# A change to a kernel

A Trainium2 kernel in raw Bass. Each change is traced through the code before it is run; then its result is given, and at the end why.

## The inputs

The reference program's inputs, by name, type and shape:

~~~text
L0_attn_x: float32 [1, 2048, 128]
L0_attn_Wq: float32 [128, 128]
L0_attn_Wk: float32 [128, 128]
L0_attn_Wv: float32 [128, 128]
L0_attn_Wqkv: float32 [384, 128]
L0_attn_bqkv: float32 [384]
L0_attn_Wop: float32 [32, 128]
L0_attn_W2: float32 [1, 32]
L0_attn_b2: float32 [1]
L0_ffn_Wqkv: float32 [6, 128, 3072]
L0_ffn_q_scale: float32 [6, 64]
L0_ffn_k_scale: float32 [6, 64]
L0_ffn_Wo: float32 [6, 1024, 128]
L0_ffn_ln_g: float32 [6, 128]
L0_ffn_ln_b: float32 [6, 128]
L0_ffn_W1: float32 [6, 128, 682]
L0_ffn_b1: float32 [6, 682]
L0_ffn_W2: float32 [6, 341, 128]
L0_ffn_b2: float32 [6, 128]
~~~

## The kernel

This version passes the check below. Parts that the changes do not touch are left out, as marked.

~~~python
from contextlib import ExitStack
import concourse.bass as bass
from concourse import mybir
F32 = mybir.dt.float32
I32 = mybir.dt.int32
BF16 = mybir.dt.bfloat16
ALU = mybir.AluOpType
ACT = mybir.ActivationFunctionType
AX = mybir.AxisListType.X
P = 128
L = 2048
D = 128
HALF = D // 2
TILES = L // P
DEPTH = 6
HEADS = 16
DH = 64
PAIRS = HEADS // 2
INNER = HEADS * DH
WIN = 32
WINS = P // WIN
SLOTS = 2 * WIN
HID = int(D * 4 * 2 / 3)
HCH = (HID + P - 1) // P
CHUNK = [min(P, HID - c * P) for c in range(HCH)]
UNITS = DEPTH * TILES
DUOS = UNITS // 2
W2T = 2 * P
PAD = WIN
EPS = 1e-5
QK_SCALE = 8.0
NEG = -1e30
MAGIC = float(0x5F3759DF - (1 << 22) - (1 << 31))
FOLD_STEP = 9
LN_PARTS = ((0, 0, 16), (1, 0, 12), (1, 12, 16), (2, 0, 4), (2, 4, 8), (2, 8, 12), (2, 12, 16))
STEPS = UNITS + 7
GH = 4
GD = D // GH
LEARNED = 32
WINDOWS = (32.0, 64.0, 128.0, 256.0)
BIG = 1e18
class Step:
    def __init__(self, s, block):
        self.s, self.block = s, block
    def on(self, lag):
        return 0 <= self.s - lag < UNITS
    def unit(self, lag):
        return self.s - lag
    def tiles(self, u):
        return self.block * UNITS + min(max(u + 1, 0), UNITS)
    def duo_on(self, lag):
        return (self.s - lag) % 2 == 0 and 0 <= (self.s - lag) // 2 < DUOS
    def duo(self, lag):
        return (self.s - lag) // 2
    def duos(self, d):
        return self.block * DUOS + min(max(d + 1, 0), DUOS)
    def roots(self, s):
        full = self.block * (UNITS + 3)
        return full + (max(s + 1, 0) if s < UNITS else UNITS + min((s - UNITS) // 2 + 1, 3))
def folded_at(st):
    if st.block or not st.on(0):
        return None
    u = st.unit(0)
    if 1 <= u <= 4:
        return 0, u - 1
    layer, phase = u // TILES + 1, u % TILES - FOLD_STEP
    return (layer, phase) if layer < DEPTH and 0 <= phase < 4 else None
def duo_col(d):
    return PAD + d % (TILES // 2) * W2T
def duo_layer(d):
    return d // (TILES // 2)
def wait(eng, sem, value):
    if value > 0:
        eng.wait_ge(sem, value)
def steps(block, body):
    for s in range(STEPS):
        body(Step(s, block))
def build(nc, x, fWqkv, fqs, fks, fWo, fg, fb, fW1, fb1, fW2, fb2,
          aWqT, aWqkvT, abqkT, abv, aWopT, aW2T, ab2,
          c_rope, c_decay, c_mask, c_ident, c_dist, out):
    vo_scr = nc.dram_tensor("vo_scr", (DEPTH, P, HEADS * D), F32, kind="Internal").ap()
    w1_scr = nc.dram_tensor("w1_scr", (DEPTH, P, 2 * HID), F32, kind="Internal").ap()
    ctx = ExitStack()
    with ctx:
        def sb(name, shape, dt=F32):
            return ctx.enter_context(nc.sbuf_tensor(name, shape, dt))
        def sem(name):
            return ctx.enter_context(nc.semaphore(name))
        x_res = sb("x_res", [P, TILES, D])
# ... lines 90 to 93 left out
        ident = sb("ident", [P, P])
# ... lines 95 to 103 left out
        w_qk = sb("w_qk", [P, 2, 2 * INNER])
        w_vo = sb("w_vo", [P, 2, HEADS, D])
# ... lines 106 to 110 left out
        ARENA = 30400
        arena = sb("arena", [P, ARENA])
        used = [0]
        def carve(n):
            a = arena[:, used[0]:used[0] + n]
            used[0] += n
            assert used[0] <= ARENA, used[0]
            return a
# ... lines 119 to 144 left out
        table = [carve(4 * DH) for _ in range(3)]
        f_wv, f_wo, f_wvt = carve(INNER), carve(INNER), carve(INNER)
        used[0] = stage0
        ln_scratch = carve(TILES * D)
        mask_in = hid.rearrange("p c t -> p (c t)")[:, 0:4 * SLOTS].rearrange("p (e t k) -> p e t k", e=2, t=2)
        used[0] = 0
        g_q = carve(L)
        g_k = carve(L)
        g_v = carve(L).rearrange("p (t d) -> p t d", d=D)
        g_dist = carve(L)
        g_s = [[carve(L) for _ in range(2)] for _ in range(2)]
        g_pt = [carve(L) for _ in range(GH)]
        g_mask = [carve(L) for _ in range(2)]
        g_relu, g_in = g_pt[0], g_pt[1]
        g_xt, g_h = g_s[0][0], g_s[0][1][:, 0:512]
        g_w = carve(D + 3 * D + LEARNED + 1)
        g_w2 = carve(GH)
        g_bqk = carve(2)
        g_bv = carve(D)
        g_b2 = carve(1)
        g_thr = carve(TILES * GH).rearrange("p (t h) -> p t h", h=GH)
        g_dx = carve(TILES)
        g_mx = carve(2 * 2 * 4).rearrange("p (b e c) -> p b e c", b=2, e=2)
        g_nm = carve(2 * 2).rearrange("p (b e) -> p b e", b=2)
        g_sum = carve(GH * 2)
        g_rs = carve(GH * 2)
        g_ot = carve(P)
        G_UNITS = TILES * GH // 2
        g_chunks, g_groups = [], []
# ... lines 174 to 181 left out
        def ln_tile(n, t):
            if n == 2:
                c0 = (3 - t // 4) * 512 + t % 4 * D
                return g_dist[:, c0:c0 + D]
            return (ln_scratch, ln_between)[n][:, t * D:(t + 1) * D]
        A = ctx.enter_context(nc.psum_tensor("ps_a", [P, 1024], F32))
        TT = ctx.enter_context(nc.psum_tensor("ps_t", [P, 1024], F32))
        T = [TT[:, n * 512:(n + 1) * 512] for n in range(2)]
        S = ctx.enter_context(nc.psum_tensor("ps_s", [P, 1024], F32))
        H = [ctx.enter_context(nc.psum_tensor(f"ps_h{n}", [P, 512], F32)) for n in range(2)]
        def s_bank(k, e):
            return (A, S)[k % 2][:, e * 512:e * 512 + 512]
        def start_bank(g):
            return (T[0], T[1], S[:, 0:512], S[:, 512:1024])[g]
        def post_banks(g):
            return ((T[0], T[1]), (A[:, 0:512], A[:, 512:1024]), (T[0], T[1]), (S[:, 0:512], S[:, 512:1024]))[g]
        def ln_bank(n, g):
            return (A[:, 0:512], A[:, 512:1024], T[0], T[1])[g] if n == 1 else start_bank(g)
        (const_in, gain_in, late_in, id_in, x_in, w0_in, w1_in, w_in, g_win, zero_done, misc_done, cast_done, out_done) = map(
            sem, "const_in gain_in late_in id_in x_in w0_in w1_in w_in g_win zero_done misc_done cast_done out_done".split())
        start_lo, start_hi = map(sem, "start_lo start_hi".split())
        (ln_stats, ln_mv, ln_rstd, ln_norm, ln_ps, ln_lo) = map(
            sem, "ln_stats ln_mv ln_rstd ln_norm ln_ps ln_lo".split())
        post_ps, post_add, stream_in = map(sem, "post_ps post_add stream_in".split())
        fold_in, wvt_ps, wvt_sb, vo_ps, vo_sb, bias_ps, bias_sb, w1g_done, fold_out0, fold_out1 = map(
            sem, "fold_in wvt_ps wvt_sb vo_ps vo_sb bias_ps bias_sb w1g_done fold_out0 fold_out1".split())
        fold_out = (fold_out0, fold_out1)
# ... lines 209 to 217 left out
        (mix_ps, y1_ps, res1, cen_ps, var_done, xn_done, xnt_ps, xnt_sb, h_ps, gelu_done, hid_done, y2_ps, res2) = map(
            sem, "mix_ps y1_ps res1 cen_ps var_done xn_done xnt_ps xnt_sb h_ps gelu_done hid_done y2_ps res2".split())
# ... lines 220 to 223 left out
        g_sps, g_msk, g_smx, g_nmx, g_exp = map(sem, "g_sps g_msk g_smx g_nmx g_exp".split())
        g_tps, g_pt_sb, g_ops, g_otsb, g_ops2, g_rsd, g_upd = map(
            sem, "g_tps g_pt_sb g_ops g_otsb g_ops2 g_rsd g_upd".split())
        CONST_DMAS, GAIN_DMAS, LATE_DMAS = 6, 7, 15
        G_DMAS = 7 + GH
        def weights_in(block, layer):
            return 16 * 2 * layer if block == 0 else 16 * (2 * (DEPTH - 1) + 8 + 4 * max(layer - 1, 0))
        block = ctx.enter_context(nc.Block())
        @block.sync
        def _(sp):
# ... lines 234 to 236 left out
            def load_fold(layer):
                sp.dma_start(f_wv, fWqkv[layer][:, 2 * INNER:3 * INNER]).then_inc(fold_in, 16)
                sp.dma_start(f_wo.rearrange("p (c n) -> p c n", c=PAIRS),
                             fWo[layer].rearrange("(c p) n -> p c n", p=P)).then_inc(fold_in, 16)
            def load_w1(layer):
                sp.dma_start(w_1[:, layer % 2, :], fW1[layer]).then_inc(w1_in, 16)
            def load_w2(layer, landed):
                sp.dma_start(w_2[:, layer % 2, :].rearrange("p (c n) -> p c n", c=HCH), fW2[layer]).then_inc(landed, 16)
            def load_qk(layer):
                sp.dma_start(w_qk[:, layer % 2, :], fWqkv[layer][:, 0:2 * INNER]).then_inc(w_in, 16)
                load_w2(layer, w_in)
            def load_folded(layer):
                sp.dma_start(w_vo[:, layer % 2].rearrange("p h n -> p (h n)"), vo_scr[layer]).then_inc(w_in, 16)
                sp.dma_start(w_1[:, layer % 2, :], w1_scr[layer]).then_inc(w_in, 16)
            def load_gain(l0, l1, landed):
                gain = qk_gain[:].rearrange("p l (a h d) -> p l a h d", a=4, h=2)
                for a, src in ((0, fqs), (2, fks)):
                    row = src.rearrange("l (h d) -> l h d", h=2)
                    sp.dma_start(qk_gain[:, l0:l1, a * DH:(a + 1) * DH], src[l0:l1].partition_broadcast(P))\
                      .then_inc(landed, 16)
                    for h in range(2):
                        sp.dma_start(gain[:, l0:l1, a + 1, h, :], row[l0:l1, 1 - h, :].partition_broadcast(P))\
                          .then_inc(landed, 16)
            sp.dma_start(ident[:], c_ident).then_inc(id_in, 16)
            sp.dma_start(w_qk[:, 0, :], fWqkv[0][:, 0:2 * INNER]).then_inc(w0_in, 16)
            sp.dma_start(rope[:, 0:4, :], c_rope[:, 0:4, :]).then_inc(gain_in, 16)
            load_gain(0, 1, gain_in)
# ... lines 264 to 279 left out
            for layer in range(DEPTH):
                if layer >= 1:
                    sp.wait_ge(vo_ps, 2 * layer)
                    load_fold(layer)
                    if layer >= 2:
                        sp.wait_ge(y2_ps, (layer - 1) * TILES // 2)
                        sp.wait_ge(fold_out[layer % 2], 32 * (layer // 2))
                    load_w1(layer)
                    load_qk(layer)
                sp.wait_ge(vo_sb, 2 * layer + 2)
                sp.wait_ge(w1g_done, layer + 1)
                sp.dma_start(vo_scr[layer], w_vo[:, layer % 2].rearrange("p h n -> p (h n)"))\
                  .then_inc(fold_out[layer % 2], 16)
                sp.dma_start(w1_scr[layer], w_1[:, layer % 2, :]).then_inc(fold_out[layer % 2], 16)
            for n in range(2):
                sp.wait_ge(fold_out[n], 32 * DEPTH // 2)
            sp.wait_ge(red_k, UNITS)
            sp.wait_ge(add_k, UNITS)
            for dst, src in ((g_dist, c_dist), (g_w[:, 0:D], aWqT), (g_w[:, D:4 * D], aWqkvT),
                             (g_w[:, 4 * D:4 * D + LEARNED], aWopT),
                             *((g_w[g * LEARNED:(g + 1) * LEARNED, 4 * D + LEARNED:4 * D + LEARNED + 1], aW2T)
                               for g in range(GH)),
                             (g_bqk, abqkT), (g_bv, abv.partition_broadcast(P)), (g_b2, ab2.partition_broadcast(P))):
                sp.dma_start(dst, src).then_inc(g_win, 16)
            load_qk(0)
            load_folded(0)
            sp.wait_ge(y2_ps, DUOS)
            load_qk(1)
            load_folded(1)
            for layer in range(2, DEPTH):
                sp.wait_ge(y2_ps, DUOS + (layer - 1) * TILES // 2)
                load_qk(layer)
                load_folded(layer)
            for g in range(4):
                sp.wait_ge(post_add, 4 + g + 1)
                sp.dma_start(out[0].rearrange("(t p) d -> p t d", p=P)[:, 4 * g:4 * g + 4, :],
                             x_res[:, 4 * g:4 * g + 4, :]).then_inc(out_done, 16)
            sp.wait_ge(out_done, 4 * 16)
        @block.gpsimd
        def _(pool):
            pool.memset(half_pow[:], -0.5).then_inc(misc_done, 1)
            def layer_norm_rstd(part):
                n, t0, t1 = LN_PARTS[part]
                pool.wait_ge(ln_mv, part + 1)
                pool.tensor_scalar(rstd[:, t0:t1], mv[:, t0:t1, 1], EPS, None, ALU.add).then_inc(ln_rstd, 1)
                pool.wait_ge(ln_rstd, 2 * part + 1)
                pool.tensor_tensor(rstd[:, t0:t1], rstd[:, t0:t1], half_pow[:, t0:t1], ALU.pow).then_inc(ln_rstd, 1)
            def make_table(st, u):
                wait(pool, t1_k, st.tiles(u - 3))
                wait(pool, sw_k, st.tiles(u - 3))
                if st.block == 0 and u == 4:
                    pool.wait_ge(late_in, 16 * LATE_DMAS)
                pool.tensor_tensor(table[u % 3], rope[:, u % TILES, :], qk_gain[:, u // TILES, :], ALU.mult)\
                    .then_inc(table_ready, 1)
            def body(st):
                def swap_halves(u, n, raw_s, sw_s):
                    tab = table[u % 3][:, (2 * n + 1) * DH:(2 * n + 2) * DH]
                    pool.wait_ge(table_ready, st.tiles(u))
                    pool.wait_ge(raw_s, st.tiles(u))
                    pool.tensor_tensor(swapped.rearrange("p (c d) -> p c d", d=DH),
                                       raw[n].rearrange("p (c d) -> p c d", d=DH),
                                       tab.unsqueeze(1).to_broadcast([P, HEADS, DH]), ALU.mult).then_inc(sw_s, 1)
                def add_swapped(u, n, sw_s, t1_s, add_s):
                    r = rot[n][u % 2]
                    pool.wait_ge(sw_s, st.tiles(u))
                    pool.wait_ge(t1_s, st.tiles(u))
                    pool.tensor_tensor(r, r, swapped, ALU.add).then_inc(add_s, 1)
                def normalise(u, n, add_s, rot_s):
                    r = rot[n][u % 2].rearrange("p (h d) -> p h d", d=DH)
                    pool.wait_ge(add_s, st.tiles(u))
                    pool.wait_ge(root_done, st.roots(u))
                    pool.tensor_tensor(r, r, rn[u % 2][:, n * HEADS:(n + 1) * HEADS].unsqueeze(2)
                                       .to_broadcast([P, HEADS, DH]), ALU.mult).then_inc(rot_s, 1)
                u = st.unit(0)
                if st.on(0):
# ... lines 355 to 364 left out
            def zero_blocks():
                pool.memset(arena[:, 0:zeroed], 0.0).then_inc(zero_done, 1)
# ... lines 367 to 374 left out
            for part in range(1, 7):
                layer_norm_rstd(part)
            pool.wait_ge(g_upd, TILES)
            zero_blocks()
            for u in range(2):
# ... lines 380 to 382 left out
        def _(dve):
            def layer_norm_stats(part):
                n, t0, t1 = LN_PARTS[part]
                for t in range(t0, t1):
                    last = dve.bn_stats(stats[:, t, :], x_res[:, t, :])
                last.then_inc(ln_stats, 1)
                dve.wait_ge(ln_stats, part + 1)
                for t in range(t0, t1):
                    last = dve.bn_aggr(mv[:, t, :], stats[:, t, :])
                last.then_inc(ln_mv, 1)
            def layer_norm(part):
                n, t0, t1 = LN_PARTS[part]
                dve.wait_ge(ln_rstd, 2 * part + 2)
                dve.wait_ge(ln_mv, part + 1)
                for t in range(t0, t1):
                    done = dve.tensor_scalar(ln_tile(n, t), x_res[:, t, :], mv[:, t, 0:1],
                                             rstd[:, t:t + 1], ALU.subtract, ALU.mult)
                    if t % 4 == 3:
                        done.then_inc(ln_norm, 1)
            def post(n, g):
                dve.wait_ge(post_ps, 4 * n + g + 1)
                for h, bank in enumerate(post_banks(g)):
                    dst = x_res[:, 4 * g:4 * g + 4, h * HALF:(h + 1) * HALF]
                    last = dve.scalar_tensor_tensor(dst, bank[:, 0:4 * HALF].rearrange("p (t d) -> p t d", t=4),
                                                    0.5, dst, ALU.mult, ALU.add)
                last.then_inc(post_add, 1)
            root_steps = [0]
            def roots(st):
# ... lines 411 to 414 left out
                def chained(op):
                    op.then_inc(root_step, 1)
                    root_steps[0] += 1
                    dve.wait_ge(root_step, root_steps[0])
# ... lines 419 to 439 left out
                chained(dve.tensor_tensor(t, r, u, ALU.mult))
                dve.scalar_tensor_tensor(dst, t, 1.875, y, ALU.add, ALU.mult).then_inc(root_done, 1)
            def body(st):
                s3 = S[:].rearrange("p (h k) -> p h k", k=SLOTS)
                def first_part(u, n, raw_s, turned, t1_s):
                    tab = table[u % 3][:, 2 * n * DH:(2 * n + 1) * DH]
                    dve.wait_ge(raw_s, st.tiles(u))
                    dve.wait_ge(table_ready, st.tiles(u))
                    wait(dve, turned, 2 * st.tiles(u - 2))
                    dve.tensor_tensor(rot[n][u % 2].rearrange("p (h d) -> p h d", d=DH),
                                      A[:].rearrange("p (h d) -> p h d", d=DH),
                                      tab.unsqueeze(1).to_broadcast([P, HEADS, DH]), ALU.mult).then_inc(t1_s, 1)
                def sums(u, n, sq_s, red_s):
                    dve.wait_ge(sq_s, st.tiles(u))
                    dve.tensor_reduce(ss[:, n * HEADS:(n + 1) * HEADS], square[n].rearrange("p (h d) -> p h d", d=DH),
                                      AX, ALU.add).then_inc(red_s, 1)
                def hidden(d, c):
                    k = CHUNK[c]
                    dve.wait_ge(gelu_done, HCH * st.duos(d - 1) + c + 1)
                    wait(dve, y2_ps, st.duos(d - 1))
                    dve.scalar_tensor_tensor(hid[0:k, c, :], H[0][0:k, 0:W2T], b1[0:k, duo_layer(d), c, 0:1],
                                             gelu[0:k, c, :], ALU.add, ALU.mult).then_inc(hid_done, 1)
# ... lines 462 to 469 left out
                if st.on(2):
                    v = u - 2
                    dve.wait_ge(scores_ps, st.tiles(v))
                    dve.tensor_reduce(smax, s3, AX, ALU.max).then_inc(max_done, 1)
                if even and st.duo_on(6):
                    d = st.duo(6)
# ... lines 476 to 478 left out
                    dve.tensor_tensor(lo, H[1][0:HALF, 0:W2T], lo, ALU.add)
                    dve.tensor_tensor(hi, H[1][HALF:P, 0:W2T], hi, ALU.add).then_inc(res1, 1)
                if st.on(2):
                    dve.wait_ge(max_done, st.tiles(v))
# ... lines 483 to 491 left out
                if st.on(2):
                    dve.wait_ge(exp_done, st.tiles(v))
                    dve.tensor_reduce(ssum, s3, AX, ALU.add).then_inc(sum_done, 1)
                    dve.wait_ge(sum_done, st.tiles(v))
                    dve.reciprocal(rsum, ssum).then_inc(rsum_done, 1)
# ... lines 497 to 517 left out
                if even and st.duo_on(8):
                    d = st.duo(8)
                    c0, b = duo_col(d), duo_layer(d)
                    dve.wait_ge(y2_ps, st.duos(d))
                    lo, hi = stream[0:HALF, c0:c0 + W2T], stream[HALF:P, c0 + 1:c0 + 1 + W2T]
                    dve.scalar_tensor_tensor(lo, H[0][0:HALF, W2T:2 * W2T], b2_col[0:HALF, b:b + 1], lo,
                                             ALU.add, ALU.add)
                    dve.scalar_tensor_tensor(hi, H[0][HALF:P, W2T:2 * W2T], b2_col[HALF:P, b:b + 1], hi,
                                             ALU.add, ALU.add).then_inc(res2, 1)
            def start(n, blk):
                for g in range(4):
                    c0 = PAD + g * 512
                    dve.wait_ge(ln_ps, 4 * n + g + 1)
                    dve.tensor_copy(stream[HALF:P, c0 + 1:c0 + 513], start_bank(g)[HALF:P, :]).then_inc(start_hi, 1)
            def fold_bias(layer):
                if layer == 0:
                    dve.wait_ge(late_in, 16 * LATE_DMAS)
                dve.wait_ge(bias_ps, layer + 1)
                hb = TT[:, 0:HCH * 2].rearrange("p (c e) -> p c e", c=HCH)
                dve.tensor_tensor(b1[:, layer, 0:2, :], hb[:, 0:2, :], b1_in[:, layer, 0:2, :], ALU.add)
                dve.tensor_tensor(b1[0:CHUNK[2], layer, 2, :], hb[0:CHUNK[2], 2, :], b1_in[0:CHUNK[2], layer, 2, :],
                                  ALU.add).then_inc(bias_sb, 1)
            def fold_gain(layer):
                dve.wait_ge(bias_ps, layer + 1)
                dve.tensor_scalar(w_1[:, layer % 2, :], w_1[:, layer % 2, :], ln_g[:, layer:layer + 1], None,
                                  ALU.mult).then_inc(w1g_done, 1)
            dve.memset(stream[:, 0:PAD], 0.0)
            dve.memset(stream[HALF:P, PAD:PAD + 1], 0.0).then_inc(stream_in, 1)
# ... lines 546 to 552 left out
            dve.tensor_scalar(center[:], ident[:], -1.0 / D, None, ALU.add)
            dve.tensor_copy(ident_b[:], ident[:]).then_inc(cast_done, 1)
            steps(0, body)
            post(0, 3)
# ... lines 557 to 562 left out
            dve.wait_ge(g_win, 16 * G_DMAS)
            dve.tensor_reduce(g_w2, ident[:].rearrange("p (g k) -> p g k", g=GH), AX, ALU.add).then_inc(g_w2_done, 1)
            dve.wait_ge(g_w2_done, 1)
            dve.tensor_scalar(g_w2, g_w2, g_w[:, 4 * D + LEARNED:4 * D + LEARNED + 1], None, ALU.mult)\
               .then_inc(g_w2_done, 1)
            def keys_and_values(g):
                cols = slice(g * 512, (g + 1) * 512)
                dve.wait_ge(g_k_ps, g + 1)
                dve.tensor_scalar(g_k[:, cols], (S[:, 512:1024], T[1])[g % 2], g_bqk[:, 1:2], None, ALU.add)\
                   .then_inc(g_k_sb, 1)
            def values(g):
                dve.wait_ge(g_v_ps, g + 1)
                dve.tensor_tensor(g_v[:, 4 * g:4 * g + 4, :],
                                  A[:, g % 2 * 512:g % 2 * 512 + 512].rearrange("p (t d) -> p t d", d=D),
                                  g_bv.unsqueeze(1).to_broadcast([P, 4, D]), ALU.add).then_inc(g_v_sb, 1)
            for g in range(4):
                dve.wait_ge(g_qin_sb, g + 1)
# ... lines 580 to 586 left out
               .then_inc(g_zc, 1)
            keys_and_values(2)
            dve.wait_ge(g_zc, 2)
            dve.tensor_scalar(g_dx, g_dx, 1.0, None, ALU.add).then_inc(g_zc, 1)
            dve.wait_ge(g_zc, 3)
            dve.reciprocal(g_dx, g_dx).then_inc(g_zc, 1)
            dve.wait_ge(g_zc, 4)
            for h in range(GH):
                last = dve.tensor_scalar(g_thr[:, :, h], g_dx, float(L), WINDOWS[h], ALU.mult, ALU.add)
            last.then_inc(g_thr_done, 1)
            dve.wait_ge(g_thr_done, 1)
            keys_and_values(3)
            def mask_rows(n):
                t, keys = n // 2, L - n // 2 * P
                for e in range(2):
                    h = n % 2 * 2 + e
                    dve.tensor_scalar(g_mask[e][:, 0:keys], g_dist[:, 0:keys], g_thr[:, t, h:h + 1], -BIG,
                                      ALU.is_gt, ALU.mult).then_inc(g_msk, 1)
            def masked_scores(n):
                b = n % 2
                dve.wait_ge(g_msk, 2 * n + 2)
                if n >= 2:
                    dve.wait_ge(g_tps, g_groups[n - 2][-1][0] + 1)
                for k, c, w in g_chunks[n]:
                    for e in range(2):
                        cols = slice(c * 512, c * 512 + w)
                        dve.wait_ge(g_sps, 2 * k + e + 1)
                        dve.tensor_tensor_reduce(g_s[b][e][:, cols], s_bank(k, e)[:, 0:w], g_mask[e][:, cols],
                                                 2.0 / float(L) ** 0.5, -3.0e38, ALU.add, ALU.max,
                                                 g_mx[:, b, e, c:c + 1]).then_inc(g_smx, 1)
                dve.wait_ge(g_smx, 2 * g_chunks[n][-1][0] + 2)
                dve.tensor_reduce(g_nm[:, b, :], g_mx[:, b, :, 0:len(g_chunks[n])], AX, ALU.max, negate=True)\
                   .then_inc(g_nmx, 1)
            def update(t):
                dve.wait_ge(g_ops2, t + 1)
                b = t % 2
                dve.reciprocal(g_rs[:, GH * b:GH * b + GH], g_sum[:, GH * b:GH * b + GH]).then_inc(g_rsd, 1)
                dve.wait_ge(g_rsd, t + 1)
                for h in range(GH):
                    c = slice(h * GD, (h + 1) * GD)
                    last = dve.scalar_tensor_tensor(x_res[:, t, c], H[1][:, h * GD:(h + 1) * GD],
                                                    g_rs[:, GH * b + h:GH * b + h + 1], x_res[:, t, c],
                                                    ALU.mult, ALU.add)
                last.then_inc(g_upd, 1)
                if t % 4 == 1 and t > 4:
                    layer_norm(2 + t // 4)
                if t % 4 == 3:
                    dve.wait_ge(g_upd, t + 1)
                    layer_norm_stats(3 + t // 4)
            mask_rows(0)
            for g in range(4):
                values(g)
            for n in range(G_UNITS + 4):
                if n < G_UNITS:
                    masked_scores(n)
                if n + 1 < G_UNITS:
                    mask_rows(n + 1)
                if n >= 4 and n % 2 == 0:
                    update((n - 4) // 2)
            layer_norm(6)
            start(2, 1)
            steps(1, body)
            post(1, 3)
        @block.scalar
        def _(act):
            def body(st):
                def hidden(d, c):
                    k = CHUNK[c]
                    act.wait_ge(h_ps, HCH * st.duos(d - 1) + c + 1)
                    wait(act, hid_done, HCH * st.duos(d - 1))
                    act.activation(gelu[0:k, c, :], H[0][0:k, W2T:2 * W2T], ACT.Gelu,
                                   bias=b1[0:k, duo_layer(d), c, 1:2]).then_inc(gelu_done, 1)
                def keep_raw(u, n, proj_s, sw_s, sq_s, raw_s):
                    act.wait_ge(proj_s, st.tiles(u))
                    wait(act, sw_s, st.tiles(u - 1))
                    wait(act, sq_s, st.tiles(u - 1))
                    dst = raw[n].rearrange("p (c h d) -> p c h d", h=2, d=DH // 2)
                    src = A[:].rearrange("p (c h d) -> p c h d", h=2, d=DH // 2)
                    for h in range(2):
                        last = act.activation(dst[:, :, h, :], src[:, :, 1 - h, :], ACT.Copy)
                    last.then_inc(raw_s, 1)
                def squared(u, n, raw_s, red_s, sq_s):
                    wait(act, red_s, st.tiles(u - 1))
                    act.wait_ge(raw_s, st.tiles(u))
                    act.activation(square[n], raw[n], ACT.Square).then_inc(sq_s, 1)
                def queries(v, n):
                    act.wait_ge(qt_ps, 2 * st.tiles(v) - 1 + n)
                    wait(act, scores_ps, st.tiles(v - 1))
                    act.activation(q_t[:, n * 512:(n + 1) * 512], T[n], ACT.Copy).then_inc(qt_sb, 1)
                u, even = st.unit(0), st.s % 2 == 0
                if not even and st.duo_on(7):
# ... lines 678 to 696 left out
                if not even and st.duo_on(7):
                    d = st.duo(7)
                    act.wait_ge(xnt_ps, st.duos(d))
                    wait(act, h_ps, HCH * st.duos(d - 1))
                    act.activation(xn_t, H[0][:, 0:W2T], ACT.Copy).then_inc(xnt_sb, 1)
                if st.on(1):
                    queries(u - 1, 0)
# ... lines 704 to 717 left out
                if st.on(1):
# ... lines 719 to 722 left out
                    for n in range(2):
                        act.wait_ge(kt_ps, 2 * st.tiles(v) - 1 + n)
                        act.activation(k_t[v % 2][:, 4 * n:4 * n + 4, WIN:WIN + P],
                                       T[n].rearrange("p (c t) -> p c t", c=4), ACT.Copy).then_inc(kt_sb, 1)
                if st.on(0):
                    squared(u, 1, raw_k, red_k, sq_k)
# ... lines 729 to 735 left out
                if st.on(2):
# ... lines 737 to 745 left out
                    act.activation(here[:, 0:2], A[:].rearrange("p (w h t) -> p w h t", w=2, t=WIN),
                                   ACT.Copy).then_inc(mean_a, 1)
                    act.activation(here[:, 2:4], TT[:].rearrange("p (w h t) -> p w h t", w=2, t=WIN),
                                   ACT.Copy).then_inc(mean_t, 1)
            def fold(layer, phase):
                if phase == 0:
                    act.wait_ge(wvt_ps, layer + 1)
                    wait(act, vo_ps, 2 * layer)
                    act.activation(f_wvt, TT[:], ACT.Copy).then_inc(wvt_sb, 1)
                elif phase < 3:
                    here = w_vo[:, layer % 2].rearrange("p (e c) n -> p e c n", e=2)
                    half = PAIRS // 2
                    act.wait_ge(vo_ps, 2 * layer + phase)
                    wait(act, fold_out[layer % 2], 32 * (layer // 2))
                    wait(act, y1_ps, (layer - 1) * TILES // 2)
                    act.activation(here[:, :, (phase - 1) * half:phase * half, :],
                                   TT[:].rearrange("p (e c n) -> p e c n", e=2, n=D), ACT.Copy).then_inc(vo_sb, 1)
            def start(n, blk):
                for g in range(4):
                    c0 = PAD + g * 512
                    act.wait_ge(ln_ps, 4 * n + g + 1)
                    act.activation(stream[0:HALF, c0:c0 + 512], start_bank(g)[0:HALF, :], ACT.Copy).then_inc(start_lo, 1)
            start(0, 0)
            steps(0, body)
            def turned(g):
                act.wait_ge(ln_ps, 4 + g + 1)
                act.activation(g_xt[:, g * 512:(g + 1) * 512], ln_bank(1, g), ACT.Copy).then_inc(ln_lo, 1)
            def query_input(g):
                act.wait_ge(g_qin, g + 1)
                act.activation(g_in[:, g * 512:(g + 1) * 512], A[:, g % 2 * 512:g % 2 * 512 + 512], ACT.Copy)\
                   .then_inc(g_qin_sb, 1)
# ... lines 777 to 784 left out
            def queries(g):
                act.wait_ge(g_q_ps, g + 1)
                act.activation(g_q[:, g * 512:(g + 1) * 512], (S[:, 0:512], T[0])[g % 2], ACT.Identity,
                               bias=g_bqk[:, 0:1]).then_inc(g_q_sb, 1)
            queries(0)
            queries(1)
            act.wait_ge(g_hps, 1)
            act.activation(g_h, H[1][:], ACT.Copy).then_inc(g_hsb, 1)
            queries(2)
            act.wait_ge(g_zc, 1)
            act.activation(g_dx, g_dx, ACT.Exp, scale=-1.0).then_inc(g_zc, 1)
            queries(3)
            for n in range(G_UNITS + 2):
                if n >= 3 and n % 2 == 1:
                    t = (n - 3) // 2
                    act.wait_ge(g_ops, t + 1)
                    wait(act, g_ops2, t)
                    act.activation(g_ot, H[0][:, 0:P], ACT.Copy).then_inc(g_otsb, 1)
                if 1 <= n <= G_UNITS:
                    t, pair = (n - 1) // 2, (n - 1) % 2
                    wait(act, g_ops, t)
                    for gidx, e, c, w in g_groups[n - 1]:
                        act.wait_ge(g_tps, gidx + 1)
                        act.activation(g_pt[2 * pair + e][:, c * 512:c * 512 + w], T[gidx % 2][:, 0:w], ACT.Copy)\
                           .then_inc(g_pt_sb, 1)
                if n < G_UNITS:
                    t = n // 2
                    act.wait_ge(g_nmx, n + 1)
                    if t >= 2:
                        act.wait_ge(g_rsd, t - 1)
                    for e in range(2):
                        h = n % 2 * 2 + e
                        row = g_s[n % 2][e][:, 0:L - t * P]
                        act.activation(row, row, ACT.Exp, bias=g_nm[:, n % 2, e:e + 1],
                                       accum_out=g_sum[:, GH * (t % 2) + h:GH * (t % 2) + h + 1]).then_inc(g_exp, 1)
            start(2, 1)
            steps(1, body)
        @block.tensor
        def _(pe):
            def ln_transposes(n, g):
                pe.wait_ge(ln_norm, 4 * n + g + 1)
                for k in range(4):
                    last = pe.transpose(ln_bank(n, g)[:, k * P:(k + 1) * P], ln_tile(n, 4 * g + k), ident[:])
                last.then_inc(ln_ps, 1)
            def post(n, g):
                pe.wait_ge(res2, n * DUOS + DUOS - TILES // 2 + 2 * g + 2)
                if g == 0:
                    pe.wait_ge(mean_t, (n + 1) * UNITS)
# ... lines 833 to 869 left out
            def fold_read(layer, phase):
                if phase == 0:
                    pe.wait_ge(wvt_sb, layer + 1)
                elif phase < 3:
                    pe.wait_ge(vo_sb, 2 * layer + phase)
                else:
                    pe.wait_ge(bias_sb, layer + 1)
            def body(st):
                def transposes(src, s):
                    for n in range(2):
                        for c in range(4 * n, 4 * n + 4):
                            last = pe.transpose(T[n][:, c % 4 * P:(c % 4 + 1) * P], src[:, c * P:(c + 1) * P], ident[:])
                        last.then_inc(s, 1)
                def project(u, part, sem_out):
                    c0 = PAD + u % TILES * P
                    for n in range(2):
                        off = part * INNER + n * 512
                        last = pe.matmul(A[:, n * 512:(n + 1) * 512], stream[:, c0:c0 + P],
                                         w_qk[:, u // TILES % 2, off:off + 512], start=True, stop=True)
                    last.then_inc(sem_out, 1)
                def means(v):
                    src = prob_t.rearrange("p (h k t) -> p k h t", h=HEADS, k=2)
                    for k in range(2):
                        for w in range(WINS):
                            r = slice(w * WIN, (w + 1) * WIN)
                            dst = (A, TT)[w // 2][:, w % 2 * 512:(w % 2 + 1) * 512]
                            last = pe.matmul(dst, x_win[v % 3][r, k, :], src[r, k], start=(k == 0), stop=(k == 1))
                    last.then_inc(mean_ps, 1)
                def mixed(d, heads):
                    for h in heads:
                        last = pe.matmul(H[1][:, 0:W2T], w_vo[:, duo_layer(d) % 2, h, :],
                                         g_t[d % 2][:, h].rearrange("p j t -> p (j t)"),
                                         start=(h == 0), stop=(h == HEADS - 1))
                    return last
                def hidden(d, c):
                    k = CHUNK[c]
                    if c:
                        pe.wait_ge(hid_done, HCH * st.duos(d - 1) + c)
                    for e in range(2):
                        off = e * HID + c * P
                        last = pe.matmul(H[0][0:k, e * W2T:(e + 1) * W2T], w_1[:, duo_layer(d) % 2, off:off + k],
                                         xn_t, start=True, stop=True)
                    last.then_inc(h_ps, 1)
# ... lines 913 to 994 left out
                if even and st.duo_on(8):
# ... lines 996 to 1000 left out
                    for c in range(HCH):
                        last = pe.matmul(H[0][:, W2T:2 * W2T], w_2[0:CHUNK[c], duo_layer(d) % 2, c * D:(c + 1) * D],
                                         hid[0:CHUNK[c], c, :], start=(c == 0), stop=(c == HCH - 1))
                    last.then_inc(y2_ps, 1)
                if st.on(0):
                    wait(pe, prob_done, st.tiles(u - 2))
# ... lines 1007 to 1068 left out
            for g in range(4):
# ... lines 1070 to 1073 left out
                pe.matmul(A[:, (g % 2) * 512:(g % 2) * 512 + 512], g_w[:, 0:D], g_xt[:, g * 512:(g + 1) * 512],
                          start=True, stop=True).then_inc(g_qin, 1)
            def queries_keys(g):
                cols = slice(g * 512, (g + 1) * 512)
                pe.wait_ge(g_qin_sb, g + 1)
                wait(pe, g_q_sb, g - 1)
                pe.matmul((S[:, 0:512], T[0])[g % 2], g_w[:, D:2 * D], g_in[:, cols], start=True, stop=True)\
                  .then_inc(g_q_ps, 1)
                wait(pe, g_k_sb, g - 1)
                pe.matmul((S[:, 512:1024], T[1])[g % 2], g_w[:, 2 * D:3 * D], g_in[:, cols], start=True, stop=True)\
                  .then_inc(g_k_ps, 1)
            def values(g):
                wait(pe, g_qin_sb, 4)
                wait(pe, g_v_sb, g - 1)
                for k in range(4):
                    t = 4 * g + k
                    last = pe.matmul(A[:, g % 2 * 512 + k * D:g % 2 * 512 + (k + 1) * D], g_in[:, t * P:(t + 1) * P],
                                     g_w[:, 3 * D:4 * D], start=True, stop=True)
                last.then_inc(g_v_ps, 1)
# ... lines 1093 to 1110 left out
            pe.wait_ge(g_v_sb, 4)
            def scores(n, chunk):
                k, c, w = chunk
                t = n // 2
                wait(pe, g_smx, 2 * (k - 1))
                for e in range(2):
                    h = n % 2 * 2 + e
                    r = slice(h * GD, (h + 1) * GD)
                    pe.matmul(s_bank(k, e)[:, 0:w], g_q[r, t * P:(t + 1) * P],
                              g_k[r, t * P + c * 512:t * P + c * 512 + w], start=True, stop=True).then_inc(g_sps, 1)
            def transpose_group(n, group):
                gidx, e, c, w = group
                pe.wait_ge(g_exp, 2 * n + e + 1)
                wait(pe, g_pt_sb, gidx - 1)
                for k in range(w // P):
                    last = pe.transpose(T[gidx % 2][:, k * P:(k + 1) * P],
                                        g_s[n % 2][e][:, c * 512 + k * P:c * 512 + (k + 1) * P], ident[:])
                last.then_inc(g_tps, 1)
            def attend(t):
                pe.wait_ge(g_pt_sb, g_groups[2 * t + 1][-1][0] + 1)
                pe.wait_ge(g_zc, 1)
                wait(pe, g_otsb, t)
                for k in range(TILES - t):
                    for h in range(GH):
                        c = slice(h * GD, (h + 1) * GD)
                        last = pe.matmul(H[0][c, 0:P], g_v[:, t + k, c], g_pt[h][:, k * P:(k + 1) * P],
                                         start=(k == 0), stop=(k == TILES - t - 1), skip_group_check=True)
                last.then_inc(g_ops, 1)
            for n in range(G_UNITS + 4):
                chunks = g_chunks[n] if n < G_UNITS else []
                groups = g_groups[n - 1] if 1 <= n <= G_UNITS else []
                for i in range(max(len(chunks), (len(groups) + 1) // 2, 1)):
                    if i < len(chunks):
                        scores(n, chunks[i])
                    if i == 0 and n >= 3 and n % 2 == 1 and (n - 3) // 2 < TILES:
                        attend((n - 3) // 2)
                    if i == 0 and n >= 4 and n % 2 == 0:
                        t = (n - 4) // 2
                        pe.wait_ge(g_otsb, t + 1)
                        wait(pe, g_upd, t)
                        pe.transpose(H[1][:, 0:P], g_ot, ident[:]).then_inc(g_ops2, 1)
                    for group in groups[2 * i:2 * i + 2]:
                        transpose_group(n - 1, group)
            pe.wait_ge(g_pt_sb, g_groups[-1][-1][0] + 1)
            pe.wait_ge(g_smx, 2 * g_chunks[-1][-1][0] + 2)
            for g in range(4):
                ln_transposes(2, g)
            pe.wait_ge(zero_done, 2)
            steps(1, body)
            post(1, 3)
def constants():
    import numpy as np
    half = np.arange(0, DH, 2, dtype=np.float32)
    inv_freq = (1.0 / np.power(np.float32(10000.0), half / np.float32(DH))).astype(np.float32)
    t = np.arange(L, dtype=np.float32)
    angle = (t[:, None] * inv_freq[None, :]).astype(np.float64)
# ... lines 1167 to 1173 left out
    decay = np.tile(base ** (P // (WIN // 2)), 4).astype(np.float32)[:, None]
# ... lines 1175 to 1182 left out
def kernel(**inputs):
# ... lines 1184 to 1200 left out
    args = {k: nc.dram_tensor(k, v.shape, mybir.dt.from_np(v.dtype), kind="ExternalInput").ap()
            for k, v in arrays.items()}
    out = nc.dram_tensor("out", (1, L, D), F32, kind="ExternalOutput").ap()
# ... lines 1204 to 1207 left out
~~~

## The check

Each version is built for the chip and then run in the instruction-level simulator with its race detector on. The run must end, and the outputs must be finite and agree with the reference within bounds. A version can fail by a data race, a semaphore race, a deadlock, NaN or inf, wrong values, a read of memory that it has not written, or a refusal by the build. The simulator fills memory that was never written with NaN and refuses most reads of bytes that still belong to an earlier tile. The race detector takes semaphore waits and drains, with what follows from them, as order. Queue order serves between TensorE's matmuls and transposes, except in the row-tile case below; on another engine it does not order a compute instruction's write after an earlier compute instruction's read, whatever the distance. It also counts as data races, when nothing orders them, two engines on one PSUM bank and 32-partition quadrant, reads included; two matmuls from different row tiles of one tiling mode into one bank and quadrant; and two Pool instructions in which different Q7 cores both read or both write the same 16 partitions, the cores being counted from each operand's start partition. A wait on an engine's compute instruction covers its earlier compute instructions. Most reads of SBUF or PSUM bytes last written under another tensor's name are refused, padding included.

## Change 1, to the kernel above

~~~diff
--- before.py
+++ after.py
@@ -154,7 +154,8 @@
         g_dist = carve(L)
         g_s = [[carve(L) for _ in range(2)] for _ in range(2)]
         g_pt = [carve(L) for _ in range(GH)]
-        g_mask = [carve(L) for _ in range(2)]
+        g_mask = [[carve(L) for _ in range(2)],
+                  [w_vo[:, 1].rearrange("p h n -> p (h n)"), w_qk[:, 1, :]]]
         g_relu, g_in = g_pt[0], g_pt[1]
         g_xt, g_h = g_s[0][0], g_s[0][1][:, 0:512]
         g_w = carve(D + 3 * D + LEARNED + 1)
@@ -191,6 +192,8 @@
         H = [ctx.enter_context(nc.psum_tensor(f"ps_h{n}", [P, 512], F32)) for n in range(2)]
         def s_bank(k, e):
             return (A, S)[k % 2][:, e * 512:e * 512 + 512]
+        def t_bank(gidx):
+            return (T[0], T[1], H[1][:])[gidx % 3]
         def start_bank(g):
             return (T[0], T[1], S[:, 0:512], S[:, 512:1024])[g]
         def post_banks(g):
@@ -303,7 +306,7 @@
                 sp.dma_start(dst, src).then_inc(g_win, 16)
             load_qk(0)
             load_folded(0)
-            sp.wait_ge(y2_ps, DUOS)
+            sp.wait_ge(g_nmx, G_UNITS)
             load_qk(1)
             load_folded(1)
             for layer in range(2, DEPTH):
@@ -596,27 +599,6 @@
             last.then_inc(g_thr_done, 1)
             dve.wait_ge(g_thr_done, 1)
             keys_and_values(3)
-            def mask_rows(n):
-                t, keys = n // 2, L - n // 2 * P
-                for e in range(2):
-                    h = n % 2 * 2 + e
-                    dve.tensor_scalar(g_mask[e][:, 0:keys], g_dist[:, 0:keys], g_thr[:, t, h:h + 1], -BIG,
-                                      ALU.is_gt, ALU.mult).then_inc(g_msk, 1)
-            def masked_scores(n):
-                b = n % 2
-                dve.wait_ge(g_msk, 2 * n + 2)
-                if n >= 2:
-                    dve.wait_ge(g_tps, g_groups[n - 2][-1][0] + 1)
-                for k, c, w in g_chunks[n]:
-                    for e in range(2):
-                        cols = slice(c * 512, c * 512 + w)
-                        dve.wait_ge(g_sps, 2 * k + e + 1)
-                        dve.tensor_tensor_reduce(g_s[b][e][:, cols], s_bank(k, e)[:, 0:w], g_mask[e][:, cols],
-                                                 2.0 / float(L) ** 0.5, -3.0e38, ALU.add, ALU.max,
-                                                 g_mx[:, b, e, c:c + 1]).then_inc(g_smx, 1)
-                dve.wait_ge(g_smx, 2 * g_chunks[n][-1][0] + 2)
-                dve.tensor_reduce(g_nm[:, b, :], g_mx[:, b, :, 0:len(g_chunks[n])], AX, ALU.max, negate=True)\
-                   .then_inc(g_nmx, 1)
             def update(t):
                 dve.wait_ge(g_ops2, t + 1)
                 b = t % 2
@@ -624,7 +606,7 @@
                 dve.wait_ge(g_rsd, t + 1)
                 for h in range(GH):
                     c = slice(h * GD, (h + 1) * GD)
-                    last = dve.scalar_tensor_tensor(x_res[:, t, c], H[1][:, h * GD:(h + 1) * GD],
+                    last = dve.scalar_tensor_tensor(x_res[:, t, c], H[0][:, W2T + h * GD:W2T + (h + 1) * GD],
                                                     g_rs[:, GH * b + h:GH * b + h + 1], x_res[:, t, c],
                                                     ALU.mult, ALU.add)
                 last.then_inc(g_upd, 1)
@@ -633,15 +615,46 @@
                 if t % 4 == 3:
                     dve.wait_ge(g_upd, t + 1)
                     layer_norm_stats(3 + t // 4)
-            mask_rows(0)
+            def mask_rows(n, e):
+                t, keys = n // 2, L - n // 2 * P
+                h = n % 2 * 2 + e
+                dve.tensor_scalar(g_mask[n % 2][e][:, 0:keys], g_dist[:, 0:keys], g_thr[:, t, h:h + 1], -BIG,
+                                  ALU.is_gt, ALU.mult).then_inc(g_msk, 1)
+            def masked_scores(n):
+                b = n % 2
+                last = len(g_chunks[n]) - 1
+                dve.wait_ge(g_msk, 2 * n + 2)
+                if n >= 2:
+                    dve.wait_ge(g_tps, g_groups[n - 2][-1][0] + 1)
+                for k, c, w in g_chunks[n]:
+                    for e in range(2):
+                        cols = slice(c * 512, c * 512 + w)
+                        dve.wait_ge(g_sps, 2 * k + e + 1)
+                        dve.tensor_tensor_reduce(g_s[b][e][:, cols], s_bank(k, e)[:, 0:w], g_mask[b][e][:, cols],
+                                                 2.0 / float(L) ** 0.5, -3.0e38, ALU.add, ALU.max,
+                                                 g_mx[:, b, e, c:c + 1]).then_inc(g_smx, 1)
+                    if n + 1 < G_UNITS and 1 <= c < last:
+                        mask_rows(n + 1, c - 1)
+                    if c == 0 and last > 0 and n >= 4 and n % 2 == 0:
+                        update((n - 4) // 2)
+                dve.wait_ge(g_smx, 2 * g_chunks[n][-1][0] + 2)
+                dve.tensor_reduce(g_nm[:, b, :], g_mx[:, b, :, 0:len(g_chunks[n])], AX, ALU.max, negate=True)\
+                   .then_inc(g_nmx, 1)
+                if last == 0 and n % 2 == 0:
+                    update((n - 4) // 2)
+                if n + 1 < G_UNITS:
+                    for e in range(max(last - 1, 0), 2):
+                        mask_rows(n + 1, e)
+            mask_rows(0, 0)
+            mask_rows(0, 1)
             for g in range(4):
                 values(g)
+            dve.wait_ge(y2_ps, DUOS)
+            dve.wait_ge(fold_out[1], 32 * DEPTH // 2)
             for n in range(G_UNITS + 4):
                 if n < G_UNITS:
                     masked_scores(n)
-                if n + 1 < G_UNITS:
-                    mask_rows(n + 1)
-                if n >= 4 and n % 2 == 0:
+                elif n % 2 == 0:
                     update((n - 4) // 2)
             layer_norm(6)
             start(2, 1)
@@ -805,7 +818,7 @@
                     wait(act, g_ops, t)
                     for gidx, e, c, w in g_groups[n - 1]:
                         act.wait_ge(g_tps, gidx + 1)
-                        act.activation(g_pt[2 * pair + e][:, c * 512:c * 512 + w], T[gidx % 2][:, 0:w], ACT.Copy)\
+                        act.activation(g_pt[2 * pair + e][:, c * 512:c * 512 + w], t_bank(gidx)[:, 0:w], ACT.Copy)\
                            .then_inc(g_pt_sb, 1)
                 if n < G_UNITS:
                     t = n // 2
@@ -1121,36 +1134,46 @@
             def transpose_group(n, group):
                 gidx, e, c, w = group
                 pe.wait_ge(g_exp, 2 * n + e + 1)
-                wait(pe, g_pt_sb, gidx - 1)
+                wait(pe, g_pt_sb, gidx - 2)
                 for k in range(w // P):
-                    last = pe.transpose(T[gidx % 2][:, k * P:(k + 1) * P],
+                    last = pe.transpose(t_bank(gidx)[:, k * P:(k + 1) * P],
                                         g_s[n % 2][e][:, c * 512 + k * P:c * 512 + (k + 1) * P], ident[:])
                 last.then_inc(g_tps, 1)
             def attend(t):
                 pe.wait_ge(g_pt_sb, g_groups[2 * t + 1][-1][0] + 1)
                 pe.wait_ge(g_zc, 1)
-                wait(pe, g_otsb, t)
+                wait(pe, g_upd, t)
                 for k in range(TILES - t):
                     for h in range(GH):
                         c = slice(h * GD, (h + 1) * GD)
                         last = pe.matmul(H[0][c, 0:P], g_v[:, t + k, c], g_pt[h][:, k * P:(k + 1) * P],
                                          start=(k == 0), stop=(k == TILES - t - 1), skip_group_check=True)
                 last.then_inc(g_ops, 1)
+            stream_of_chunks = [(n, chunk) for n in range(G_UNITS) for chunk in g_chunks[n]]
+            issued = 0
             for n in range(G_UNITS + 4):
-                chunks = g_chunks[n] if n < G_UNITS else []
                 groups = g_groups[n - 1] if 1 <= n <= G_UNITS else []
-                for i in range(max(len(chunks), (len(groups) + 1) // 2, 1)):
-                    if i < len(chunks):
-                        scores(n, chunks[i])
-                    if i == 0 and n >= 3 and n % 2 == 1 and (n - 3) // 2 < TILES:
-                        attend((n - 3) // 2)
-                    if i == 0 and n >= 4 and n % 2 == 0:
-                        t = (n - 4) // 2
-                        pe.wait_ge(g_otsb, t + 1)
-                        wait(pe, g_upd, t)
-                        pe.transpose(H[1][:, 0:P], g_ot, ident[:]).then_inc(g_ops2, 1)
-                    for group in groups[2 * i:2 * i + 2]:
+                here = g_chunks[min(n, G_UNITS - 1)][-1][0] + 1
+                ahead = min(g_chunks[n - 1][-1][0] + 3 if n else 2, len(stream_of_chunks)) if n < G_UNITS else issued
+                while issued < ahead:
+                    scores(*stream_of_chunks[issued])
+                    issued += 1
+                if n >= 3 and n % 2 == 1 and (n - 3) // 2 < TILES:
+                    attend((n - 3) // 2)
+                if n >= 4 and n % 2 == 0:
+                    t = (n - 4) // 2
+                    pe.wait_ge(g_otsb, t + 1)
+                    wait(pe, g_upd, t)
+                    pe.transpose(H[0][:, W2T:W2T + P], g_ot, ident[:]).then_inc(g_ops2, 1)
+                for i in range(0, len(groups), 2):
+                    for group in groups[i:i + 2]:
                         transpose_group(n - 1, group)
+                    if issued < here:
+                        scores(*stream_of_chunks[issued])
+                        issued += 1
+                while issued < here:
+                    scores(*stream_of_chunks[issued])
+                    issued += 1
             pe.wait_ge(g_pt_sb, g_groups[-1][-1][0] + 1)
             pe.wait_ge(g_smx, 2 * g_chunks[-1][-1][0] + 2)
             for g in range(4):
~~~

### Trace

1. Hunks in order.
 - `g_mask` becomes two pairs. Pair 0 is carved from the arena as before; pair 1 is `w_vo[:, 1]` (16·128 = 2048 columns) and `w_qk[:, 1, :]` (2·1024 = 2048 columns).
 - `t_bank(gidx)` rotates T[0], T[1], H[1].
 - SP waits `g_nmx >= G_UNITS` (32) instead of `y2_ps >= DUOS` before loading layer 1 of block 1.
 - `update` reads `H[0][:, W2T + ...]`, columns 256..383.
 - `mask_rows(n, e)` is split per e; `masked_scores` interleaves it and `update`. DVE gains waits on `y2_ps` and `fold_out[1]`.
 - ACT copies from `t_bank`.
 - PE: `g_pt_sb` wait is `gidx - 2`, `attend` waits `g_upd` t, scores are issued ahead, and the `g_ot` transpose goes to H[0].

2. Does the first mask in the weight slot meet an earlier user? `mask_rows(0, 0)` and `(0, 1)` use the arena pair. `mask_rows(1, e)` runs inside `masked_scores(0)`, after `dve.wait_ge(y2_ps, DUOS)` and `dve.wait_ge(fold_out[1], 32 * DEPTH // 2)`.
 PE's last y2 of block 0 follows its projections and mixes, and a wait covers earlier instructions of that engine. Layers 1, 3, 5 give 3·32 = 96, so all DMA reads of w_vo slot 1 have landed. The ACT writes there precede those DMAs through `sp.wait_ge(vo_sb, 2 * layer + 2)`. Those two waits close it.

3. Does the SP reload overwrite a mask in use, or lose the `y2_ps` cover for w_1 and w_2? `g_nmx` is incremented once per unit, 32 in all. The last increment follows `dve.wait_ge(g_smx, ...)`, after every masked read. `mask_rows(31)` is issued during n = 30. DVE had itself passed `y2_ps >= DUOS`, so the old order follows transitively. Block 1 needs these loads only after the attention stage, so the later load holds nobody in a ring. The reload covers all of both slots.

4. Are all masks made once, before use? `g_chunks` is left out; chunks of 512 over L − 128t columns are read from `c * 512` and the old loops.
 - last = 3: c = 1 and 2 make e = 0 and 1; the tail range(2, 2) is empty.
 - last = 2: c = 1 makes e = 0; range(1, 2) makes e = 1.
 - last = 1 or 0: the tail makes both.
 So `g_msk >= 2n + 2` is right. Unit n+1 overwrites the pair read by n−1, and `masked_scores(n−1)` ended with a wait for its last `g_smx`. That wait orders the write after the read, which DVE queue order would not.

5. Are the updates complete? n = 4..22 even call t = 0..9 after chunk 0 (last > 0). n = 24..30 call t = 10..13 through `if last == 0`. n = 32 and 34 call 14 and 15. Sixteen updates, each once.

6. `update` also runs `layer_norm` into g_dist: do masks still need those columns?
 - t = 5 (n = 14): columns 1536..2047; later masks start at n = 15, keys 1152.
 - t = 9 (n = 22): columns 1024..1535; keys by then are 640 or fewer.
 - t = 13 (n = 30): columns 512..1023; keys 128.
 - `layer_norm(6)` writes columns 0..511 after the loop.
 Earlier mask reads are completed by the `g_msk` wait at the head of the same or an earlier `masked_scores`; for n = 31 the count is 64. No conflict.

7. Is the three-bank rotation safe? Group 3 reuses T[0] after group 0; it waits `g_pt_sb >= 1`. Generally group gidx waits for gidx − 2 copies, which includes copy gidx − 3. First use of H[1] is group 2, with no `g_pt_sb` wait. It does wait `g_exp`; ACT reaches that exp only after copying H[1] to `g_h` and after `act.wait_ge(g_zc, 1)`. Some writers of this prologue are left out, but these printed waits put its H[1] copy and the first zc result before the transpose. At the end `g_pt_sb` of the last group covers all three banks.

8. H[0] now holds both the attend sums (0..127) and the turned result (256..383). The Trainium skill's PSUM page says two engines on one bank and quadrant collide even at disjoint columns, so the whole bank must be handed over.
 - PE transpose t waits `g_otsb >= t + 1`: ACT's read is over.
 - DVE waits `g_ops2 >= t + 1`: PE's write is over.
 - `attend(t + 1)` waits `g_upd >= t + 1`: DVE's read is over.
 - ACT's next read waits `g_ops >= t + 2`.
 The bank passes PE, ACT, PE, DVE, PE in a closed chain. The start flag of `attend` clears bits of the whole bank, but no sum is open at the transpose, and DVE reads data, not bits. For block 1, `zero_done` 2 follows `g_upd` 16.

9. Score banks: chunk k waits `g_smx >= 2(k − 1)`, meaning chunks through k − 2, the previous user of that bank pair. Units differ in row tile, so queue order alone would not serve; the semaphore orders it. The two e of one chunk use different banks. Issuing ahead leaves this rule unchanged.

10. Can the lookahead deadlock? At n = 0, two chunks go out, then the rest as DVE consumes; no groups exist.
 At n = 4 (chunks 16..19) PE first issues 16 and 17. Chunk 17 needs 15, the last of unit 3, which DVE reaches after `g_tps` of unit 1, issued at PE n = 2. PE then waits `g_otsb` 1; ACT makes it at its n = 3 from `attend(0)` of PE n = 3. The transpose follows, DVE's update after chunk 16 proceeds, and chunk 18 comes after a pair of transposes. ACT drains those before its exp(4), so its `g_nmx` 5 wait does not hold them.
 At n = 5, `attend(1)` needs `g_upd` 1, done in DVE unit 4.

11. Single-chunk units: at n = 24 the lookahead issues units 24 and 25; the second needs only unit 23 consumed. At n = 25 it issues 26, needing chunk 24, which DVE consumes before update(10). `attend(11)` needs `g_upd` 11, that update(10), whose `g_ops2` was issued at PE n = 24. At n = 26, chunk 27 needs chunk 25, consumed after that update. At n = 31 `min(..., len(...))` stops the count, and for n ≥ 32 `ahead = issued`. No ring appears.

12. Other reuses: `masked_scores(n)` writes g_s[b] after `g_tps` of n − 2, which follows exp n − 2, covering g_nm and g_mx too. exp waits `g_rsd >= t − 1`; the reciprocal of t − 2 lies in DVE unit 2t before its `g_nmx`, or in the one-chunk case after it but without needing ACT's later work. g_rs of t − 2 is read before `g_upd`, which PE waits on before the `g_ops2` that admits t.

13. Legality: DVE reads and writes full-partition fp32 SBUF with one PSUM input per instruction, ACT reads H[1], PE writes 512 columns at most. No arena growth.

14. Forecast: no fault was found. The riskiest access is the turned result sharing bank H[0] with the attend sums; `wait(pe, g_upd, t)` in `attend` closes it. The residual risk lies in left-out chunk and prologue lines. The version should pass.

Verdict before the run: it passes the check (chance of passing: 90 in 100).

### Result

The version passed the check. It also gave the right result on a Trainium2 chip.

## Why change 1 passed

A near version failed with a data race:

~~~text
PsumBankConflict: PSUM bank conflict (core 0): PE WRITE(ps_h0) and the earlier DVE READ(ps_h0) both use PSUM bank 6, partitions 0-31, and nothing orders them: the earlier instruction is DVE instruction #2585 and engine PE is only synchronized with DVE instructions through #2579.
[cut]
~~~

From that version to this one (the hunks that bear on the fault; 3 others are left out):

~~~diff
--- before.py
+++ after.py
@@ -1139,5 +1143,5 @@
                 pe.wait_ge(g_pt_sb, g_groups[2 * t + 1][-1][0] + 1)
                 pe.wait_ge(g_zc, 1)
-                wait(pe, g_otsb, t)
+                wait(pe, g_upd, t)
                 for k in range(TILES - t):
                     for h in range(GH):
~~~

The weakest place is bank `H[0]`. It now holds the `attend` sums (columns 0 to 127) and the turned result that `update` reads from `H[0][:, W2T + h * GD:...]` (256 to 383). Different columns do not help: the check and the skill's PSUM page both treat two engines on one bank and 32-partition quadrant as a conflict. PE must therefore not start `attend(t)` until DVE has finished `update(t - 1)`.

`wait(pe, g_upd, t)` in `attend` gives exactly that: `g_upd` is incremented on the last read of each `update`. Around it, `g_ops`, `g_otsb` and `g_ops2` pass the bank from PE to ACT, back to PE, then to DVE.

The near version had `wait(pe, g_otsb, t)` there, which covers only ACT's copy of `H[0][:, 0:P]`. Its message names a PE write and an earlier unordered DVE read of `ps_h0`, partitions 0-31. The pair is likely the first-head matmul of `attend` into `H[0][c, 0:P]` against a read in `update`; the turning transpose already had its own `wait(pe, g_upd, t)`.

In the original kernel `g_otsb` sufficed because `update` read `H[1]`, and the transpose into `H[1]` waited for `g_upd`. The three other hunks are not printed here, so what they change cannot be read from this page; the printed one supplies the order that the message reports missing.

The trace in hindsight. The forecast was right. Step 8 decided it: it treated `H[0]` as one bank despite disjoint columns and named "`attend(t + 1)` waits `g_upd >= t + 1`", the very order absent from the near version. The recounts agree: sixteen updates, `fold_out[1]` at 96, `g_msk` at 64, and chunks 16 to 19 in unit 4. Step 7 rested partly on left-out lines for the earlier users of `H[1]`, as it said. The passing run settles the deadlock doubts of steps 10 and 11 for this build, and the chip run gave the right result.

To carry over. When a result moves into a PSUM bank that another engine's data already uses, recheck every later PE write to that bank against the new reader, even at disjoint columns: a wait on the old reader's semaphore does not cover it unless the new reader's read also follows from that wait.
